# A change to a kernel

A Trainium2 kernel in raw Bass. Each change is traced through the code before it is run; then its result is given, and at the end why.

## The inputs

From the reference program:

~~~python
kernel_name = 'mk_gnn_resnorm_d2_gnn_r8_b1e5bc'
~~~

The reference program's inputs, by name, type and shape:

~~~text
x: float32 [6250, 128]
src: int32 [106250]
dst: int32 [106250]
edge_attr_64: float32 [106250, 64]
edge_weight: float32 [106250]
L0_gnn_w1: float32 [128, 128]
L0_gnn_w2: float32 [128, 128]
L0_gnn_a: float32 [1, 128]
L1_gnn_We1: float32 [64, 128]
L1_gnn_be1: float32 [128]
L1_gnn_We2: float32 [128, 128]
L1_gnn_be2: float32 [128]
L1_gnn_Wt: float32 [1, 128]
L1_gnn_bt: float32 [128]
L1_gnn_Wn1: float32 [256, 128]
L1_gnn_bn1: float32 [128]
L1_gnn_Wn2: float32 [128, 128]
L1_gnn_bn2: float32 [128]
~~~

## The kernel

This version passes the check below. Parts that the changes do not touch are left out, as marked.

~~~python
from contextlib import ExitStack
import concourse.bass as bass
from concourse import mybir
ALU = mybir.AluOpType
ACT = mybir.ActivationFunctionType
F32 = mybir.dt.float32
BF16 = mybir.dt.bfloat16
I32 = mybir.dt.int32
P = 128
C = 128
NODES = 6250
EDGES = 106250
HEADS = 8
HC = C // HEADS
DC = HEADS + 1
EC = 64
NB = -(-NODES // P)
NCH = 7
NC = NB // NCH
QE = 512
NQ = -(-EDGES // QE)
QP = NQ // 2
TAIL = EDGES - (NQ - 1) * QE
GQ, GT = 3, 12
NG = -(-NQ // GQ)
RG = 4
LASTQ = NQ - (NG - 1) * GQ
W = 64
NP = 6400
HALO = 2
BT = GT + 2 * HALO
LT_TILES = (NG - 1) * GT + BT
NO_NODE = 30000
BIG = float(2 ** 100)
EPS = 1e-5
RB = 4
assert NCH * NC == NB and 2 * QP == NQ and NQ % RB == 0
def is_int(v):
    return isinstance(v, int)
def need(eng, sem, value):
    if is_int(value) and value <= 0:
        return
    eng.wait_ge(sem, value)
def build(nc, x, src, dst, attr, ew, w1, w2, a, We1, be1, We2, be2, Wt, bt, Wn1, bn1, Wn2, bn2,
          hi_d, y_d, rel_d, scan_d, out):
    with ExitStack() as ctx:
        def sb(name, shape, dt=F32):
            return ctx.enter_context(nc.sbuf_tensor(name, shape, dt))
        def sem(name):
            return ctx.enter_context(nc.semaphore(name))
        T = sb("T", [P, 2 * NB, 3, C], BF16)
        acc = sb("acc", [P, 2, NP])
        L = sb("L", [P, RG, BT * HEADS])
        G = sb("G", [P, RG, GT * C])
# ... lines 55 to 58 left out
        V = sb("V", [P, GQ, QE])
        E = sb("E", [P, GQ, QE])
# ... lines 61 to 65 left out
        R3 = sb("R3", [P, P])
        R4 = sb("R4", [P, P])
        XM = sb("XM", [P, P])
        EXT = sb("EXT", [P, P])
        EXs = sb("EXs", [P, GT, DC])
        R64 = sb("R64", [P, NQ * 4])
        IDX = sb("IDX", [P, NQ * 4], I32)
        idx = sb("idx", [P, RG, GT], I32)
        baseR = sb("baseR", [1, NQ], I32)
        tabR = sb("tabR", [1, NQ], I32)
        ident = sb("ident", [P, P])
        down = sb("down", [P, P])
        up = sb("up", [P, P])
        iotaI = sb("iotaI", [P, W], I32)
        iotaF = sb("iotaF", [P, W])
        pI = sb("pI", [P, 1], I32)
        pF = sb("pF", [P, 1])
        Aw = sb("Aw", [P, HEADS])
        cols = sb("cols", [P, 8])
        W12 = sb("W12", [P, 2 * C])
        wE1 = sb("wE1", [EC, C])
        wE2 = sb("wE2", [P, C])
        wN1 = sb("wN1", [P, 2, C])
        wN2 = sb("wN2", [P, C])
        bn1B = sb("bn1B", [P, C])
        bn2R = sb("bn2R", [1, C])
        st = sb("st", [P, NCH, 6])
        mv = sb("mv", [P, 2, NCH, 2])
        ve = sb("ve", [P, 2, NCH])
        sd = sb("sd", [P, 2, NCH])
        rs = sb("rs", [P, 2, NCH])
        nm = sb("nm", [P, 2, NCH])
        rd = sb("rd", [P, NCH, HEADS])
        TF = T[:, :, :, :].rearrange("p b k c -> p (b k c)").bitcast(F32)
        xN = TF[:, 0:NB * C].rearrange("p (b c) -> p b c", b=NB)
        xT = acc[:, 0, :]
        oh2 = acc[:, 1, 0:2 * QE]
        hjr = acc[:, 1, 2 * QE:2 * QE + 4 * 2 * C].rearrange("p (r b c) -> p r b c", r=4, b=2)
        D4i = G[0:QP, 0, 0:2 * QE].bitcast(I32).rearrange("p (k e) -> p k e", k=2)
        S4i = G[0:QP, 1, 0:2 * QE].bitcast(I32).rearrange("p (k e) -> p k e", k=2)
        D4 = G[0:QP, 2, 0:2 * QE].rearrange("p (k e) -> p k e", k=2)
        S4 = msg[0:QP, 0:2 * QE].rearrange("p (k e) -> p k e", k=2)
        DR = V[0:QP, 0:2, :]
        DS = oh2[0:QP, 0:2 * QE].rearrange("p (k e) -> p k e", k=2)
        P4i = E[0:QP, 0:2, :].bitcast(I32)
        D128 = Dbc[0:QP, 0, 0:2 * QE].rearrange("p (k e) -> p k e", k=2)
        B64i = sb("B64i", [QP, 2], I32)
        B64 = sb("B64", [QP, 2])
        front = oh[0:HALO, 0:P]
        back = oh[0:16, P:2 * P]
        hiS = G[:, 3, 0:8 * C].rearrange("p (r b c) -> p r b c", r=4, b=2)
        X1 = TF[:, 0:NB * C].rearrange("p (b c) -> p b c", b=NB)
        T2 = TF[:, NB * C:3 * NB * C]
        CW = NCH * C
        def chunk_buffers(at):
            return [T2[:, (at + i) * CW:(at + i + 1) * CW].rearrange("p (b c) -> p b c", b=NCH) for i in range(2)]
        xc = chunk_buffers(0)
        xs = chunk_buffers(2)
        yS = chunk_buffers(4)
        x1T = T2[:, 6 * CW:7 * CW]
        T3 = T2[:, 7 * CW:2 * NB * C]
        Yb = T3[:, 0:RB * QE].rearrange("p (r c) -> p r c", r=RB)
        ewB = T3[:, RB * QE:2 * RB * QE].rearrange("p (r c) -> p r c", r=RB)
        atB = T3[:, 2 * RB * QE:2 * RB * QE + RB * 4 * EC].rearrange("p (r c) -> p r c", r=RB)
        atS = msg[0:EC, 0:QE]
        r1S = msg[:, QE:2 * QE]
        twS = G[:, 0, 0:QE]
        efS = G[:, 0, QE:2 * QE]
        zS = G[:, 1, 0:QE]
        hS = G[:, 1, QE:2 * QE]
        ohB = G[:, 2, 0:4 * W]
        accH = acc[:, 0, :]
        accD = acc[0:DC, 1, :]
        ps = [ctx.enter_context(nc.psum_tensor(f"ps{i}", [P, 512], F32)) for i in range(8)]
        s_w = sem("weights_loaded")
        s_col = sem("columns_loaded")
        s_x = sem("x_loaded")
        s_fill = sem("fills_done")
        s_e = sem("edge_lists_loaded")
        s_row = sem("base_row_loaded")
        s_own = sem("vector_steps")
        s_tab = sem("block_columns_made")
        s_c = sem("constants_made")
        s_c2 = sem("constants_step")
        s_p = sem("prologue_vector_steps")
        s_xt = sem("x_transposed")
        s_xtc = sem("x_transposed_copied")
        s_hh = sem("projections_ready")
        s_hic = sem("hi_copied")
        s_h1 = sem("hj_first_parts")
        s_hr = sem("hj_remainders")
        s_h2 = sem("hj_second_parts")
        s_h3 = sem("hj_third_parts")
        s_odd = sem("odd_blocks_copied")
        s_hw = [sem(f"hi_written_{i}") for i in range(4)]
        s_et = sem("edge_lists_transposed")
        s_etc = sem("edge_lists_copied")
        s_sw = sem("scan_lists_written")
        s_zero = sem("accumulators_cleared")
        s_idx = sem("indices_staged")
        s_g = [[sem(f"rows_gathered_{i}_{j}") for j in range(GQ)] for i in range(RG)]
        s_db = [sem(f"block_destinations_loaded_{i}") for i in range(RG)]
        s_ds = [sem(f"scan_destinations_loaded_{i}") for i in range(RG)]
        s_ohT = sem("block_onehots_ready")
        s_u = sem("sums_ready")
        s_v = sem("scaled_sums_ready")
        s_lk = sem("leaky_ready")
        s_log = sem("logits_ready")
        s_lc = sem("logits_copied")
        s_lt = sem("logits_transposed")
        s_lx = sem("links_spread")
        s_mask = sem("links_ready")
        s_r1 = sem("first_scan_done")
        s_sh1 = sem("carry_down_ready")
        s_r2 = sem("second_scan_done")
        s_r3 = sem("third_scan_done")
        s_sh2 = sem("carry_up_ready")
        s_r4 = sem("fourth_scan_done")
        s_xm = sem("max_subtracted")
        s_exp = sem("exponentials_ready")
        s_ext = sem("exponentials_transposed")
        s_exs = sem("exponentials_copied")
        s_oh = sem("window_onehots_ready")
        s_msg = sem("messages_ready")
        s_agg = sem("aggregates_ready")
        s_acc = sem("aggregates_added")
        s_m = {n: sem("mid_" + n) for n in ("gT", "dmax", "rd", "gat", "xs", "st", "mv", "ve", "sd", "rs", "nm",
                                            "x1", "xT", "xTc", "y", "ys", "cl")}
        s_mx = [sem(f"mid_x_loaded_{i}") for i in range(2)]
        s_yw = [sem(f"y_written_{i}") for i in range(2)]
        s_gy = [sem(f"y_gathered_{i}") for i in range(RB)]
        s_at = [sem(f"attributes_loaded_{i}") for i in range(RB)]
        s_ew = [sem(f"edge_weights_loaded_{i}") for i in range(RB)]
        s_b = {n: sem("edge_" + n) for n in ("at", "atc", "h1", "r1", "ef", "tw", "efs", "z", "zs", "h", "oh",
                                             "agg", "acc", "idx", "cl")}
        s_f = {n: sem("last_" + n) for n in ("o", "xs", "st", "mv", "ve", "sd", "rs", "nm", "x1")}
        s_out = [sem(f"output_written_{i}") for i in range(2)]
        s_passed = {n: sem("waits_passed_" + n) for n in ("sp", "pool", "pe")}
        ctx.enter_context(nc.allow_non_contiguous_dma(reason="a few hundred words in all"))
        block = ctx.enter_context(nc.Block())
        def pair_of(pair, part, blocks):
            flat = T[:, :, :, :].rearrange("p b k c -> p b (k c)")
            if is_int(pair):
                return flat[:, 4 * pair:4 * pair + 2 * blocks:2, part * C:(part + 1) * C]
            return flat[:, bass.ds(4 * pair, blocks, 2), part * C:(part + 1) * C]
        def passed(eng, name):
            eng.sem_inc(s_passed[name], 1)
        def quads(g):
            return LASTQ if is_int(g) and g == NG - 1 else GQ
        def run_steps(eng, step):
            for g in range(RG):
                step(g, g % RG, g // RG)
            turns = (NG - 1 - RG) // RG - 1
            with eng.Fori(0, turns) as k:
                for i in range(RG):
                    step(RG * k + RG + i, i, k + 1)
            for g in range(RG + RG * turns, NG + 2):
                step(g, g % RG, g // RG)
        def stage(g, lag):
            if is_int(g):
                return g - lag if 0 <= g - lag < NG else None
            return g - lag
        def later(q, lag):
            if is_int(q):
                return q - lag if 0 <= q - lag < NQ else None
            return q - lag
        def slot(r, k, lag):
            d = r - lag
            return d % RB, k + d // RB
        def run_edges(eng, edge):
            for q in range(2 * RB):
                edge(q, q % RB, q // RB)
            with eng.Fori(2, NQ // RB - 1) as k:
                for r in range(RB):
                    edge(k * RB + r, r, k)
            for q in range(NQ - RB, NQ + 4):
                edge(q, q % RB, q // RB)
        @block.sync
        def _(sp):
            sp.dma_start(W12[:, 0:C], w1).then_inc(s_w, 16)
            sp.dma_start(W12[:, C:2 * C], w2).then_inc(s_w, 16)
            FB = NB - 1
            for c in range(NC):
                b1 = min((c + 1) * NCH, FB)
                sp.dma_start(xN[:, c * NCH:b1, :],
                             x[c * NCH * P:b1 * P, :].rearrange("(b p) c -> p b c", p=P)).then_inc(s_x, 16)
            sp.wait_ge(s_fill, 10)
            sp.dma_start(xN[0:NODES - FB * P, FB, :], x[FB * P:NODES, :]).then_inc(s_x, 16)
            for lst, t in ((dst, D4i), (src, S4i)):
                sp.dma_start(t[:, 0, :], lst[0:QP * QE].rearrange("(p e) -> p e", e=QE)).then_inc(s_e, 16)
                sp.dma_start(t[0:QP - 1, 1, :],
                             lst[QP * QE:(NQ - 1) * QE].rearrange("(p e) -> p e", e=QE)).then_inc(s_e, 16)
                sp.dma_start(t[QP - 1:QP, 1, 0:TAIL],
                             lst[(NQ - 1) * QE:EDGES].rearrange("(p e) -> p e", p=1)).then_inc(s_e, 16)
            sp.dma_start(P4i[0:1, 0, 1:QE], dst[0:QE - 1].rearrange("(p e) -> p e", p=1)).then_inc(s_e, 16)
            sp.dma_start(P4i[1:QP, 0, :],
                         dst[QE - 1:QP * QE - 1].rearrange("(p e) -> p e", e=QE)).then_inc(s_e, 16)
            sp.dma_start(P4i[0:QP - 1, 1, :],
                         dst[QP * QE - 1:(NQ - 1) * QE - 1].rearrange("(p e) -> p e", e=QE)).then_inc(s_e, 16)
            sp.dma_start(P4i[QP - 1:QP, 1, 0:TAIL + 1],
                         dst[(NQ - 1) * QE - 1:EDGES].rearrange("(p e) -> p e", p=1)).then_inc(s_e, 16)
            sp.dma_start(baseR[:, :], dst[0:(NQ - 1) * QE + 1:QE].rearrange("(p q) -> p q", p=1)).then_inc(s_row, 16)
            for i, v in enumerate((a.rearrange("o c -> (o c)"), be1, be2, Wt.rearrange("o c -> (o c)"), bt)):
                sp.dma_start(cols[:, i:i + 1], v.rearrange("(c o) -> c o", o=1)).then_inc(s_col, 16)
            sp.dma_start(wE1[:, :], We1).then_inc(s_col, 16)
            sp.dma_start(wE2[:, :], We2).then_inc(s_col, 16)
            sp.dma_start(wN1[:, :, :], Wn1.rearrange("(k p) c -> p k c", p=P)).then_inc(s_col, 16)
            sp.dma_start(wN2[:, :], Wn2).then_inc(s_col, 16)
            sp.dma_start(bn1B[:, :], bn1.rearrange("(o c) -> o c", o=1).to_broadcast([P, C])).then_inc(s_col, 16)
            sp.dma_start(bn2R[:, :], bn2.rearrange("(o c) -> o c", o=1)).then_inc(s_col, 16)
            sp.wait_ge(s_p, 1)
            H0 = HALO * P
            sp.dma_start(scan_d[0:H0].rearrange("(p e) -> p e", e=P), front).then_inc(s_sw, 16)
            sp.dma_start(scan_d[H0 + NQ * QE:H0 + NQ * QE + 16 * P].rearrange("(p e) -> p e", e=P),
                         back).then_inc(s_sw, 16)
            for k in range(2):
                at = k * QP * QE
                sp.dma_start(scan_d[H0 + at:H0 + at + QP * QE].rearrange("(p e) -> p e", e=QE),
                             DS[:, k, :]).then_inc(s_sw, 16)
                sp.dma_start(rel_d[at:at + QP * QE].rearrange("(p e) -> p e", e=QE),
                             D128[:, k, :]).then_inc(s_sw, 16)
            with sp.Fori(0, NB // 8) as k:
                for r in range(4):
                    sp.wait_ge(s_hic, 4 * k + r + 1)
                    sp.dma_start(hi_d[bass.ds((k * 8 + r * 2) * P, 2 * P), :].rearrange("(b p) c -> p b c", p=P),
                                 hiS[:, r, :, :]).then_inc(s_hw[r], 16)
            sp.wait_ge(s_hic, NB // 2 + 1)
            sp.dma_start(hi_d[(NB - 1) * P:NB * P, :], hiS[:, 0, 0, :]).then_inc(s_hw[0], 16)
            sp.wait_ge(s_h3, NB // 2 + 1)
            sp.dma_start(T[0:W, 1:2 * NB:2, :, :], T[W:P, 0:2 * NB:2, :, :]).then_inc(s_odd, 16)
            sp.dma_start(T[W:P, 1:2 * NB - 1:2, :, :], T[0:W, 2:2 * NB:2, :, :]).then_inc(s_odd, 16)
            sp.wait_ge(s_sw, 16 * 6)
            def step(g, s, n):
                f = stage(g, 0)
                if f is not None:
                    need(sp, s_ohT, GQ * (f - RG + 1))
                    cnt = quads(f) * QE
                    sp.dma_start(Dbc[:, s, 0:cnt],
                                 rel_d[bass.ds(f * (GQ * QE), cnt)].rearrange("(o e) -> o e", o=1)
                                 .to_broadcast([P, cnt])).then_inc(s_db[s], 16)
                    need(sp, s_lx, f - RG + 1)
                    passed(sp, "sp")
                    sp.dma_start(Dsc[:, s, :], bass.AP(scan_d.tensor, f * (GT * P), [[P, BT], [1, P + 1]])
                                 ).then_inc(s_ds[s], 16)
            run_steps(sp, step)
            sp.wait_ge(s_acc, 2 * NQ)
            def load_x(c):
                if c >= NC:
                    return
                need(sp, s_m["xs"], c - 1)
                b1 = min((c + 1) * NCH, FB)
                if b1 < (c + 1) * NCH:
                    sp.dma_start(xc[c % 2][0:NODES - FB * P, NCH - 1, :], x[FB * P:NODES, :]).then_inc(s_mx[c % 2], 16)
                sp.dma_start(xc[c % 2][:, 0:b1 - c * NCH, :],
                             x[c * CW:b1 * P, :].rearrange("(b p) c -> p b c", p=P)).then_inc(s_mx[c % 2], 16)
            load_x(0)
            load_x(1)
            for c in range(NC):
                sp.wait_ge(s_m["ys"], c + 1)
                sp.dma_start(y_d[c * CW:(c + 1) * CW, :].rearrange("(b p) c -> p b c", p=P),
                             yS[c % 2]).then_inc(s_yw[c % 2], 16)
                load_x(c + 2)
            def load(q, r, last=False):
                need(sp, s_b["at"], q - RB + 1)
                need(sp, s_b["tw"], q - RB + 1)
                if not last:
                    sp.dma_start(atB[:, r, :].rearrange("p (t c) -> p t c", c=EC),
                                 attr[bass.ds(q * QE, QE), :].rearrange("(t p) c -> p t c", p=P)).then_inc(s_at[r], 16)
                    sp.dma_start(ewB[:, r, :], ew[bass.ds(q * QE, QE)].rearrange("(o e) -> o e", o=1)
                                 .to_broadcast([P, QE])).then_inc(s_ew[r], 16)
                    return
                full = TAIL // P
                e0 = q * QE
                sp.wait_ge(s_b["cl"], 1)
                sp.dma_start(atB[:, r, 0:full * EC].rearrange("p (t c) -> p t c", c=EC),
                             attr[e0:e0 + full * P, :].rearrange("(t p) c -> p t c", p=P)).then_inc(s_at[r], 16)
                sp.dma_start(atB[0:TAIL - full * P, r, full * EC:(full + 1) * EC],
                             attr[e0 + full * P:EDGES, :]).then_inc(s_at[r], 16)
                sp.dma_start(ewB[:, r, 0:TAIL], ew[e0:EDGES].rearrange("(o e) -> o e", o=1)
                             .to_broadcast([P, TAIL])).then_inc(s_ew[r], 16)
            for q in range(RB):
                load(q, q)
            with sp.Fori(0, NQ // RB - 2) as k:
                for r in range(RB):
                    load(k * RB + RB + r, r)
            for q in range(NQ - RB, NQ):
                load(q, q % RB, q == NQ - 1)
            for c in range(NC):
                sp.wait_ge(s_f["x1"], c + 1)
                b1 = min((c + 1) * NCH, FB)
                sp.dma_start(out[c * CW:b1 * P, :].rearrange("(b p) c -> p b c", p=P),
                             yS[c % 2][:, 0:b1 - c * NCH, :]).then_inc(s_out[c % 2], 16)
            last = yS[(NC - 1) % 2]
            sp.dma_start(out[FB * P:NODES, :], last[0:NODES - FB * P, NCH - 1, :]).then_inc(s_out[(NC - 1) % 2], 16)
            sp.wait_ge(s_out[0], 16 * ((NC + 1) // 2 + NC % 2))
            sp.wait_ge(s_out[1], 16 * (NC // 2 + 1 - NC % 2))
        @block.gpsimd
        def _(pool):
            pool.memset(ident[:, :], 0.0).then_inc(s_c2, 1)
            pool.memset(down[:, :], 0.0).then_inc(s_c2, 1)
            pool.memset(up[:, :], 0.0).then_inc(s_c2, 1)
            pool.memset(Aw[:, :], 1.0).then_inc(s_c2, 1)
            pool.memset(X16[:, :], 1.0).then_inc(s_c2, 1)
            pool.iota(iotaI[:, :], [[1, W]], base=0, channel_multiplier=0).then_inc(s_c2, 1)
            pool.iota(pI[:, :], [[1, 1]], base=0, channel_multiplier=1).then_inc(s_c2, 1)
            pool.wait_ge(s_c2, 7)
            for m, off in ((ident, 0), (down, HEADS), (up, -HEADS)):
                pool.affine_select(out=m[:, :], in_=m[:, :], compare_op=ALU.not_equal, fill=1.0, base=off,
                                   pattern=[[-1, P]], channel_multiplier=1).then_inc(s_c, 1)
            pool.affine_select(out=Aw[:, :], in_=Aw[:, :], compare_op=ALU.is_ge, fill=0.0, base=0,
                               pattern=[[-HC, HEADS]], channel_multiplier=1).then_inc(s_c2, 1)
            pool.affine_select(out=X16[:, :], in_=X16[:, :], compare_op=ALU.is_ge, fill=0.0, base=0,
                               pattern=[[1, P]], channel_multiplier=-HEADS).then_inc(s_c2, 1)
            pool.wait_ge(s_c2, 9)
            pool.affine_select(out=X16[:, :], in_=X16[:, :], compare_op=ALU.is_ge, fill=0.0, base=HEADS - 1,
                               pattern=[[-1, P]], channel_multiplier=HEADS).then_inc(s_c, 1)
            pool.affine_select(out=Aw[:, :], in_=Aw[:, :], compare_op=ALU.is_ge, fill=0.0, base=HC - 1,
                               pattern=[[HC, HEADS]], channel_multiplier=-1).then_inc(s_c, 1)
            for i in range(4):
                pool.wait_ge(s_hw[i], 16 * (NB // 8 + (i == 0)))
            pool.wait_ge(s_etc, 16)
            pool.wait_ge(s_sw, 16 * 6)
            def step(g, s, n):
                f = stage(g, 0)
                if f is None:
                    return
                pool.wait_ge(s_idx, f + 1)
                need(pool, s_msg, f - RG + 1)
                passed(pool, "pool")
                for t in range(quads(f) * 4):
                    pool.indirect_dma_start(
                        out=G[:, s, t * C:(t + 1) * C], out_offset=None, in_=hi_d[:, :],
                        in_offset=bass.IndirectOffsetOnAxis(ap=idx[:, s, t:t + 1], axis=0)).then_inc(s_g[s][t // 4], 16)
            run_steps(pool, step)
            pool.wait_ge(s_yw[0], 16 * ((NC + 1) // 2))
            pool.wait_ge(s_yw[1], 16 * (NC // 2))
            def gather_y(q, r):
                pool.wait_ge(s_b["idx"], q + 1)
                need(pool, s_b["zs"], q - RB + 1)
                passed(pool, "pool")
                for t in range(4):
                    pool.indirect_dma_start(
                        out=Yb[:, r, t * C:(t + 1) * C], out_offset=None, in_=y_d[:, :],
                        in_offset=bass.IndirectOffsetOnAxis(ap=idx[:, r, t:t + 1], axis=0)).then_inc(s_gy[r], 16)
            for q in range(RB):
                gather_y(q, q)
            with pool.Fori(0, NQ // RB - 1) as k:
                for r in range(RB):
                    gather_y(k * RB + RB + r, r)
        U = ps[0:3]
        Lp, LTp, EXp, AG = ps[3], ps[4], ps[5], ps[6:8]
        shp = EXp[:, P:P + 2]
        @block.scalar
        def _(act):
            for c in range(NC):
                act.wait_ge(s_xt, c + 1)
                for i, w_ in ((0, 4), (1, 3)):
                    act.activation(xT[:, c * CW + i * 512:c * CW + i * 512 + w_ * P], ps[i][:, 0:w_ * P],
                                   ACT.Copy).then_inc(s_xtc, 1)
            def second_part(pair, r, blocks=2):
                act.wait_ge(s_hr, pair + 1)
                act.activation(pair_of(pair, 1, blocks), hjr[:, r, 0:blocks, :], ACT.Copy).then_inc(s_h2, 1)
            def first_parts(pair, r, k, blocks=2):
                act.wait_ge(s_hh, pair + 1)
                need(act, s_hw[r], 16 * k)
                src_ = ps[2 + r][:, 0:blocks * 2 * C].rearrange("p (b h c) -> p b h c", b=blocks, h=2)
                act.activation(hiS[:, r, 0:blocks, :], src_[:, :, 0, :], ACT.Copy).then_inc(s_hic, 1)
                act.activation(pair_of(pair, 0, blocks), src_[:, :, 1, :], ACT.Copy).then_inc(s_h1, 1)
            for r in range(4):
                first_parts(r, r, 0)
                if r:
                    second_part(r - 1, r - 1)
            with act.Fori(1, NB // 8) as k:
                for r in range(4):
                    first_parts(4 * k + r, r, k)
                    second_part(4 * k + r - 1, (r - 1) % 4)
            first_parts(NB // 2, 0, NB // 8, 1)
            second_part(NB // 2 - 1, 3)
            second_part(NB // 2, 0, 1)
            def stage_idx(f, s):
                cnt = quads(f) * 4
                act.activation(idx[:, s, 0:cnt], IDX[:, bass.ds(f * GT, cnt)], ACT.Copy).then_inc(s_idx, 1)
            act.wait_ge(s_etc, 16)
            for f in range(RG):
                stage_idx(f, f)
            def step(g, s, n):
                f, b, p = stage(g, 0), stage(g, 1), stage(g, 2)
                nq = quads(f) if f is not None else 0
                def scaled(j):
                    if j >= nq:
                        return
                    act.wait_ge(s_u, f * GQ + j + 1)
                    need(act, s_lk, (f - 1) * GQ + j + 1)
                    act.activation(V[:, j, :], U[j][:, :], ACT.Copy, scale=0.3).then_inc(s_v, 1)
                def keep(of, at, j):
                    if of is None or j >= quads(of):
                        return
                    act.wait_ge(s_log, of * GQ + j + 1)
                    logit = Lp[:, j * 32:(j + 1) * 32]
                    half = HALO * HEADS
                    if j == 0 and (not is_int(of) or of):
                        act.activation(L[:, (at - 1) % RG, BT * HEADS - half:BT * HEADS], logit[:, 0:half], ACT.Copy)
                    if j == GQ - 1:
                        act.activation(L[:, (at + 1) % RG, 0:half], logit[:, half:2 * half], ACT.Copy)
                    act.activation(L[:, at, half + j * 32:half + (j + 1) * 32], logit, ACT.Copy).then_inc(s_lc, 1)
# ... lines 471 to 477 left out
                if b is not None:
                    act.wait_ge(s_lx, b + 1)
                    need(act, s_r4, b)
                    act.activation(link[:, :], LTp[:, P:2 * P + 1], ACT.Copy, scale=BIG).then_inc(s_mask, 1)
                keep(b, (s - 1) % RG, 2)
                scaled(1)
# ... lines 484 to 493 left out
            def scale_rows(c, S, src_x, dst_x):
                act.wait_ge(S["nm"], c + 1)
                for i in range(NCH):
                    ins = act.activation(dst_x[:, i, :], src_x[:, i, :], ACT.Identity,
                                         bias=nm[:, c % 2, i:i + 1], scale=rs[:, c % 2, i:i + 1])
                ins.then_inc(S["x1"], 1)
            def deviation(c, S):
                act.wait_ge(S["ve"], c + 1)
                act.activation(sd[:, c % 2, :], ve[:, c % 2, :], ACT.Sqrt).then_inc(S["sd"], 1)
# ... lines 503 to 512 left out
            def stage_b(q, r):
                act.activation(idx[:, r, 0:4], IDX[:, bass.ds(q * 4, 4)], ACT.Copy).then_inc(s_b["idx"], 1)
            for q in range(RB):
                stage_b(q, q)
# ... lines 517 to 540 left out
        def _(dve):
            steps = [0]
            def settled(ins):
                steps[0] += 1
                ins.then_inc(s_own, 1)
                dve.wait_ge(s_own, steps[0])
# ... lines 547 to 556 left out
            dve.memset(EXs[:, :, 0:1], 1.0).then_inc(s_fill, 1)
            dve.wait_ge(s_c, 5)
            dve.wait_ge(s_c2, 7)
            dve.tensor_copy(iotaF[:, :], iotaI[:, :])
            dve.tensor_copy(pF[:, :], pI[:, :])
            dve.wait_ge(s_col, 16 * 11)
            dve.tensor_scalar(Aw[:, :], Aw[:, :], cols[:, 0:1], None, ALU.mult)
            dve.wait_ge(s_row, 16)
            settled(dve.tensor_scalar(tabR[:, :], baseR[:, :], -W, None, ALU.bitwise_and))
            dve.tensor_scalar(tabR[:, :], tabR[:, :], 3.0 * C / W, None, ALU.mult).then_inc(s_tab, 1)
            dve.wait_ge(s_e, 16 * 10)
            dve.tensor_copy(D4[:, :, :], D4i)
# ... lines 569 to 580 left out
            def remainder(pair, r, blocks=2):
                dve.wait_ge(s_h1, pair + 1)
                hj = ps[2 + r][:, 0:blocks * 2 * C].rearrange("p (b h c) -> p b h c", b=blocks, h=2)[:, :, 1, :]
                dve.tensor_tensor(hjr[:, r, 0:blocks, :], hj, pair_of(pair, 0, blocks),
                                  ALU.subtract).then_inc(s_hr, 1)
            def third_part(pair, r, blocks=2):
                dve.wait_ge(s_h2, pair + 1)
                dve.tensor_tensor(pair_of(pair, 2, blocks), hjr[:, r, 0:blocks, :], pair_of(pair, 1, blocks),
                                  ALU.subtract).then_inc(s_h3, 1)
            for r in range(4):
                remainder(r, r)
                if r:
                    third_part(r - 1, r - 1)
            with dve.Fori(1, NB // 8) as k:
                for r in range(4):
                    remainder(4 * k + r, r)
# ... lines 597 to 604 left out
            def block_onehot(f, s, n, j):
                if j == 0:
                    dve.wait_ge(s_db[s], 16 * (n + 1))
                need(dve, s_u, (f - 1) * GQ + j + 1)
                dve.tensor_scalar(ohT[:, j, :], Dbc[:, s, j * QE:(j + 1) * QE], pF[:, 0:1], None,
                                  ALU.is_equal).then_inc(s_ohT, 1)
            for j in range(GQ):
                block_onehot(0, 0, 0, j)
            def step(g, s, n):
# ... lines 614 to 616 left out
                def leaky(j):
                    if j >= nq:
                        return
                    dve.wait_ge(s_v, f * GQ + j + 1)
                    need(dve, s_log, (f - 1) * GQ + j + 1)
                    dve.tensor_tensor(E[:, j, :], U[j][:, :], V[:, j, :], ALU.max).then_inc(s_lk, 1)
                def add(j):
                    if p is None or j >= quads(p):
                        return
                    dve.wait_ge(s_agg, p * GQ + j + 1)
                    need(dve, s_acc, 2 * (p * GQ + j))
                    base = dve.value_load(baseR[0:1, bass.ds(p * GQ + j, 1)], min_val=0, max_val=NODES - 1)
                    w_ = acc[:, 0, bass.ds(base, W)]
                    dve.tensor_tensor(w_, AG[j % 2][:, 0:W], w_, ALU.add).then_inc(s_acc, 1)
                    w_ = accD[:, bass.ds(base, W)]
                    dve.tensor_tensor(w_, AG[j % 2][0:DC, W:2 * W], w_, ALU.add).then_inc(s_acc, 1)
                def nxt(j):
                    if j < nxq:
                        block_onehot(nx, (s + 1) % RG, n + (s + 1) // RG, j)
# ... lines 636 to 648 left out
                if b is not None:
                    dve.wait_ge(s_mask, b + 1)
                    dve.wait_ge(s_lt, b + 1)
                    dve.tensor_tensor_scan(R1[:, :], link[:, 0:P], LTp[:, 0:P], -1e30, ALU.add,
                                           ALU.max).then_inc(s_r1, 1)
                leaky(2)
                add(0)
                if b is not None:
                    dve.wait_ge(s_sh1, b + 1)
                    dve.tensor_tensor_scan(R2[:, :], link[:, 0:P], LTp[:, 0:P], shp[:, 0:1], ALU.add,
                                           ALU.max).then_inc(s_r2, 1)
                    dve.wait_ge(s_r2, b + 1)
# ... lines 661 to 664 left out
                if b is not None:
# ... lines 666 to 669 left out
                    need(dve, s_exp, b)
                    dve.tensor_tensor(XM[:, :], LTp[:, 0:P], R4[:, :], ALU.subtract).then_inc(s_xm, 1)
                add(2)
                if b is not None:
                    need(dve, s_agg, GQ * b)
                    cnt = quads(b) * 4
                    dve.tensor_tensor(oh[:, 0:cnt * W].rearrange("p (t n) -> p t n", n=W),
                                      iotaF[:, :].unsqueeze(1).to_broadcast([P, cnt, W]),
                                      R64[:, bass.ds(b * GT, cnt)].unsqueeze(2).to_broadcast([P, cnt, W]),
                                      ALU.is_equal).then_inc(s_oh, 1)
            run_steps(dve, step)
            def moments(c, S):
                dve.wait_ge(S["xs"], c + 1)
                for i in range(NCH):
                    ins = dve.bn_stats(st[:, i, :], xs[c % 2][:, i, :])
                ins.then_inc(S["st"], 1)
                dve.wait_ge(S["st"], c + 1)
                need(dve, S["x1"], c - 1)
                for i in range(NCH):
                    ins = dve.bn_aggr(mv[:, c % 2, i, :], st[:, i, :])
                ins.then_inc(S["mv"], 1)
                dve.wait_ge(S["mv"], c + 1)
                dve.tensor_scalar(ve[:, c % 2, :], mv[:, c % 2, :, 1], EPS, None, ALU.add).then_inc(S["ve"], 1)
            def factors(c, S):
                dve.wait_ge(S["sd"], c + 1)
                dve.reciprocal(rs[:, c % 2, :], sd[:, c % 2, :]).then_inc(S["rs"], 1)
                dve.wait_ge(S["rs"], c + 1)
                dve.scalar_tensor_tensor(out=nm[:, c % 2, :], in0=mv[:, c % 2, :, 0], scalar=-1.0,
                                         in1=rs[:, c % 2, :], op0=ALU.mult, op1=ALU.mult).then_inc(S["nm"], 1)
            BANKS = ((0, 4), (4, NCH - 4))
# ... lines 700 to 733 left out
            def edge(q, r, k):
                g4, z, e = later(q, 4), later(q, 3), later(q, 2)
                t = later(q, 0)
                if g4 is not None:
                    dve.wait_ge(s_b["agg"], g4 + 1)
                    need(dve, s_b["acc"], g4)
                    base = dve.value_load(baseR[0:1, bass.ds(g4, 1)], min_val=0, max_val=NODES - 1)
                    w_ = accH[:, bass.ds(base, W)]
                    dve.tensor_tensor(w_, ps[4][:, 0:W], w_, ALU.add).then_inc(s_b["acc"], 1)
                if z is not None:
# ... lines 744 to 749 left out
                    dve.tensor_tensor(ohB.rearrange("p (t n) -> p t n", n=W),
                                      iotaF[:, :].unsqueeze(1).to_broadcast([P, 4, W]),
                                      R64[:, bass.ds(z * 4, 4)].unsqueeze(2).to_broadcast([P, 4, W]),
                                      ALU.is_equal).then_inc(s_b["oh"], 1)
                if e is not None:
# ... lines 755 to 781 left out
        def _(pe):
            pe.wait_ge(s_c, 5)
            pe.wait_ge(s_x, 16 * (NC + 1))
            for c in range(NC):
                need(pe, s_xtc, 2 * c)
                for i in range(NCH):
                    ins = pe.transpose(ps[i // 4][:, (i % 4) * P:(i % 4 + 1) * P], xN[:, c * NCH + i, :],
                                       ident[:, :])
                ins.then_inc(s_xt, 1)
            pe.wait_ge(s_p, 1)
            for i in range(16):
                lst, k, j = i // 8, i // 4 % 2, i % 4
                need(pe, s_etc, i - 1)
                pe.transpose(ps[6 + i % 2][:, 0:QP], (DR, S4)[lst][:, k, j * P:(j + 1) * P],
                             ident[0:QP, 0:QP]).then_inc(s_et, 1)
            pe.wait_ge(s_xtc, 2 * NC)
            pe.wait_ge(s_fill, 10)
            pe.wait_ge(s_w, 32)
            for b in range(NB):
# ... lines 801 to 804 left out
                ins = pe.matmul(ps[2 + r][:, c0:c0 + 2 * C], xT[:, b * C:(b + 1) * C], W12[:, :],
                                start=True, stop=True)
                if b % 2 == 1 or b == NB - 1:
                    ins.then_inc(s_hh, 1)
            pe.wait_ge(s_hr, NB // 2 + 1)
            def step(g, s, n):
                f, b, p = stage(g, 0), stage(g, 1), stage(g, 2)
                nq = quads(f) if f is not None else 0
                def sums(j):
                    if j >= nq:
                        return
                    pe.wait_ge(s_g[s][j], 64 * (n + 1))
                    q = f * GQ + j
                    pe.wait_ge(s_ohT, q + 1)
                    need(pe, s_lk, (f - 1) * GQ + j + 1)
                    col = pe.value_load(tabR[0:1, bass.ds(q, 1)], min_val=0, max_val=(2 * NB - 1) * 3 * C)
                    for i in range(4):
                        t = 4 * j + i
                        pe.matmul(U[j][:, i * P:(i + 1) * P], G[:, s, t * C:(t + 1) * C], ident[:, :],
                                  is_transpose=True, start=(i == 0), stop=False, skip_group_check=True)
                    for part in range(3):
                        ins = pe.matmul(U[j][:, :], flatT[:, bass.ds(col + part * C, C)], ohT[:, j, :],
                                        start=False, stop=(part == 2), skip_group_check=True)
                    ins.then_inc(s_u, 1)
                def logits(of, j):
                    if of is None or j >= quads(of):
                        return
                    pe.wait_ge(s_lk, of * GQ + j + 1)
                    need(pe, s_lc, of * GQ + j)
                    for i in range(4):
                        c0 = j * 32 + i * HEADS
                        ins = pe.matmul(Lp[:, c0:c0 + HEADS], E[:, j, i * P:(i + 1) * P], Aw[:, :],
                                        start=True, stop=True)
                    ins.then_inc(s_log, 1)
                def aggregate(j):
                    if p is None or j >= quads(p):
                        return
                    if j == 0:
                        pe.wait_ge(s_oh, p + 1)
                        pe.wait_ge(s_msg, p + 1)
                        pe.wait_ge(s_exs, p + 1)
                    need(pe, s_acc, 2 * (p * GQ + j - (j > 0)))
                    for i in range(4):
                        t = 4 * j + i
                        pe.matmul(AG[j % 2][:, 0:W], msg[:, t * C:(t + 1) * C], oh[:, t * W:(t + 1) * W],
                                  start=(i == 0), stop=(i == 3))
                    for i in range(4):
                        t = 4 * j + i
                        ins = pe.matmul(AG[j % 2][0:DC, W:2 * W], EXs[:, t, :],
                                        oh[:, t * W:(t + 1) * W], start=(i == 0), stop=(i == 3))
                    ins.then_inc(s_agg, 1)
                sums(0)
                if p is not None:
                    pe.wait_ge(s_exp, p + 1)
                    need(pe, s_msg, p)
                    pe.transpose(EXp[:, 0:P], EXT[:, :], ident[:, :]).then_inc(s_ext, 1)
                bs, bn_ = (s - 1) % RG, n + (s - 1) // RG
                if b is not None:
                    pe.wait_ge(s_ds[bs], 16 * (bn_ + 1))
                    need(pe, s_xm, b)
                    pe.matmul(LTp[:, P:2 * P + 1], X16[:, :], Dsc[:, bs, :], start=True, stop=True).then_inc(s_lx, 1)
                logits(b, 2)
                sums(1)
                logits(f, 0)
                sums(2)
                if b is not None:
                    last = is_int(b) and b == NG - 1
                    pe.wait_ge(s_lc, NQ if last else (b + 1) * GQ + 1)
                    pe.wait_ge(s_mask, b + 1)
                    pe.transpose(LTp[:, 0:P], L[:, bs, :], ident[:, :]).then_inc(s_lt, 1)
                aggregate(0)
                if b is not None:
                    pe.wait_ge(s_r1, b + 1)
                    need(pe, s_msg, b)
                    pe.matmul(shp[:, 0:1], down[:, :], R1[:, P - 1:P], start=True, stop=True).then_inc(s_sh1, 1)
                logits(f, 1)
                aggregate(1)
                if b is not None:
                    pe.wait_ge(s_r3, b + 1)
                    pe.matmul(shp[:, 1:2], up[:, :], R3[:, 0:1], start=True, stop=True).then_inc(s_sh2, 1)
                aggregate(2)
            pe.wait_ge(s_tab, 1)
            pe.wait_ge(s_odd, 32)
            flatT = T[:, :, :, :].rearrange("p b k c -> p (b k c)")
            run_steps(pe, step)
            pe.wait_ge(s_acc, 2 * NQ)
            def bank(first, i):
                return ps[first + i // 4][:, (i % 4) * P:(i % 4 + 1) * P]
            for c in range(NC + 1):
                if c < NC:
                    need(pe, s_m["gat"], c)
                    for i in range(NCH):
                        n0 = (c * NCH + i) * P
                        pe.transpose(bank(0, i), accH[:, n0:n0 + P], ident[:, :])
                        ins = pe.matmul(ps[6][:, i * DC:(i + 1) * DC], accD[:, n0:n0 + P], ident[0:DC, 0:DC],
                                        start=True, stop=True)
                    ins.then_inc(s_m["gT"], 1)
                if c >= 1:
                    pe.wait_ge(s_m["x1"], c)
                    need(pe, s_m["xTc"], 2 * (c - 1))
                    for i in range(NCH):
                        ins = pe.transpose(bank(2, i), X1[:, (c - 1) * NCH + i, :], ident[:, :])
                    ins.then_inc(s_m["xT"], 1)
                    pe.wait_ge(s_m["xTc"], 2 * c)
                    need(pe, s_m["ys"], c - 1)
                    for i in range(NCH):
                        ins = pe.matmul(bank(4, i), x1T[:, i * C:(i + 1) * C], wN1[:, 0, :], start=True, stop=True)
                    ins.then_inc(s_m["y"], 1)
            def edge(q, r, k):
                g4, z, e, h, t = (later(q, lag) for lag in (4, 3, 2, 1, 0))
                if g4 is not None:
                    pe.wait_ge(s_b["h"], g4 + 1)
                    pe.wait_ge(s_b["oh"], g4 + 1)
                    need(pe, s_b["acc"], g4)
                    for i in range(4):
                        ins = pe.matmul(ps[4][:, 0:W], hS[:, i * C:(i + 1) * C], ohB[:, i * W:(i + 1) * W],
                                        start=(i == 0), stop=(i == 3))
                    ins.then_inc(s_b["agg"], 1)
                if z is not None:
                    pe.wait_ge(s_b["efs"], z + 1)
                    need(pe, s_b["zs"], z)
                    for i in range(4):
                        ins = pe.matmul(ps[3][:, i * C:(i + 1) * C], efS[:, i * P:(i + 1) * P], wN1[:, 1, :],
                                        start=True, stop=True)
                    ins.then_inc(s_b["z"], 1)
                if e is not None:
                    pe.wait_ge(s_b["r1"], e + 1)
                    need(pe, s_b["efs"], e)
                    pe.matmul(ps[2][:, :], wE2[:, :], r1S, start=True, stop=True).then_inc(s_b["ef"], 1)
                if h is not None:
                    pe.wait_ge(s_b["atc"], h + 1)
                    need(pe, s_b["r1"], h)
                    pe.matmul(ps[1][:, :], wE1[:, :], atS, start=True, stop=True).then_inc(s_b["h1"], 1)
                if t is not None:
                    last = is_int(t) and t == NQ - 1
                    pe.wait_ge(s_at[r], 16 * (k + 1) + 16 * last)
                    need(pe, s_b["atc"], t)
                    passed(pe, "pe")
                    for i in range(4):
                        ins = pe.transpose(ps[0][0:EC, i * P:(i + 1) * P], atB[:, r, i * EC:(i + 1) * EC],
                                           ident[:, :])
                    ins.then_inc(s_b["at"], 1)
            run_edges(pe, edge)
            pe.wait_ge(s_b["acc"], NQ)
            for c in range(NC):
                need(pe, s_f["xs"], c - 1)
                for i in range(NCH):
                    n0 = (c * NCH + i) * P
                    pe.matmul(bank(2 * (c % 2), i), accH[:, n0:n0 + P], wN2[:, :], start=True, stop=False)
                    ins = pe.matmul(bank(2 * (c % 2), i), accD[0:1, n0:n0 + P], bn2R[:, :], start=False, stop=True)
                ins.then_inc(s_f["o"], 1)
_INS = ["x", "src", "dst", "edge_attr_64", "edge_weight", "L0_gnn_w1", "L0_gnn_w2", "L0_gnn_a", "L1_gnn_We1",
        "L1_gnn_be1", "L1_gnn_We2", "L1_gnn_be2", "L1_gnn_Wt", "L1_gnn_bt", "L1_gnn_Wn1", "L1_gnn_bn1",
        "L1_gnn_Wn2", "L1_gnn_bn2"]
def kernel(**inputs):
    import numpy as np
    import concourse.bacc as bacc
    from concourse.bass_utils import run_bass_kernel_spmd as run
    nc = bacc.Bacc("TRN2", target_bir_lowering=False, num_devices=1)
    arrays, args = {}, []
    for name in _INS:
        v = np.ascontiguousarray(inputs[name])
        arrays[f"in_{name}"] = v
        args.append(nc.dram_tensor(f"in_{name}", v.shape, mybir.dt.from_np(v.dtype), kind="ExternalInput").ap())
    hi_d = nc.dram_tensor("hi_rows", (NB * P, C), F32, kind="Internal").ap()
    y_d = nc.dram_tensor("y_rows", (NB * P, C), F32, kind="Internal").ap()
    rel_d = nc.dram_tensor("block_destinations", (NQ * QE,), BF16, kind="Internal").ap()
    scan_d = nc.dram_tensor("scan_destinations", (HALO * P + NQ * QE + 16 * P,), F32, kind="Internal").ap()
    out = nc.dram_tensor("out", (NODES, C), F32, kind="ExternalOutput").ap()
    build(nc, *args, hi_d, y_d, rel_d, scan_d, out)
    r = run(nc, [arrays], core_ids=[0])
    return r.results[0]["out"]
~~~

## The check

Each version is built for the chip and then run in the instruction-level simulator with its race detector on. The run must end, and the outputs must be finite and agree with the reference within bounds. A version can fail by a data race, a semaphore race, a deadlock, NaN or inf, wrong values, a read of memory that it has not written, or a refusal by the build. The simulator fills memory that was never written with NaN and refuses most reads of bytes that still belong to an earlier tile.

## Change 1, to the kernel above

~~~diff
--- before.py
+++ after.py
@@ -140,6 +140,7 @@
         s_w = sem("weights_loaded")
         s_col = sem("columns_loaded")
         s_x = sem("x_loaded")
+        s_own2 = sem("own2")
         s_fill = sem("fills_done")
         s_e = sem("edge_lists_loaded")
         s_row = sem("base_row_loaded")
@@ -381,6 +382,10 @@
                                pattern=[[-1, P]], channel_multiplier=HEADS).then_inc(s_c, 1)
             pool.affine_select(out=Aw[:, :], in_=Aw[:, :], compare_op=ALU.is_ge, fill=0.0, base=HC - 1,
                                pattern=[[HC, HEADS]], channel_multiplier=-1).then_inc(s_c, 1)
+            pool.wait_ge(s_c, 5)
+            pool.indirect_dma_start(out=hi_d[:, :], out_offset=bass.IndirectOffsetOnAxis(ap=pI[:, 0:1], axis=0),
+                                    in_=ident[:, :], in_offset=None).then_inc(s_own2, 16)
+            pool.wait_ge(s_own2, 16)
             for i in range(4):
                 pool.wait_ge(s_hw[i], 16 * (NB // 8 + (i == 0)))
             pool.wait_ge(s_etc, 16)
@@ -884,6 +889,11 @@
                     pe.matmul(shp[:, 1:2], up[:, :], R3[:, 0:1], start=True, stop=True).then_inc(s_sh2, 1)
                 aggregate(2)
             pe.wait_ge(s_tab, 1)
+            flag = pe.value_load(baseR[0:1, 0:1], min_val=0, max_val=NODES - 1)
+            with pe.If(flag > 0):
+                pe.matmul(LTp[:, 0:P], ident[:, :], ident[:, :], start=True, stop=True)
+            with pe.Else():
+                pe.wait_ge(s_tab, 1)
             pe.wait_ge(s_odd, 32)
             flatT = T[:, :, :, :].rearrange("p b k c -> p (b k c)")
             run_steps(pe, step)
~~~

### Trace

1. The hunks:
   - Hunk 1 adds semaphore `s_own2`.
   - Hunk 2 adds on gpsimd a wait `s_c` >= 5, an indirect scatter of `ident` into `hi_d` indexed by `pI[:, 0:1]` with +16 on `s_own2`, and a wait for 16.
   - Hunk 3 adds on PE a `value_load` of `baseR[0:1, 0:1]`, an If with a matmul into `LTp[:, 0:P]` (bank `ps[4]`), and an Else with a wait on `s_tab`.

2. Semaphore budget and counting. The printed `sem(...)` calls come to about 134, against the 256 on the core, of which some are reserved; one more likely fits. `s_own2` has one incrementer, the scatter, and one wait at its full 16, which the DMA page gives as the point at which all data has landed. No other instruction touches it.

3. Does gpsimd block on its own `pool.wait_ge(s_c, 5)`? The `affine_select` loop increments `s_c` three times, then `X16` and `Aw` add one each: 5. All five are queued before the wait, so it passes. The instructions on either side of the added lines are the `Aw` select and the `s_hw` waits.

4. Scatter operands. `pI` is written by `pool.iota(pI...)` under `s_c2`, and `pool.wait_ge(s_c2, 7)` covers all seven of the first instructions. `ident` is written by memset and by the first select; the memset is inside the 7 and the select inside the 5 of `s_c`. The offsets are p = 0..127, unique, and `hi_d` has NB*P = 49*128 = 6272 rows, so they are in bounds. Both sides are F32 with 128 columns. gpsimd is the engine for indirect DMA. Reads of initialised, finished bytes: closed by those two waits.

5. Who else writes `hi_d` rows 0..127? In the sync block, at k=0, r=0: `sp.wait_ge(s_hic, 4 * k + r + 1)`, that is 1, then `sp.dma_start(hi_d[bass.ds((k * 8 + r * 2) * P, 2 * P), :]...)`, rows 0..255, with +16 on `s_hw[0]`. A middle trip, k=3, r=2, writes rows 3584..3839; the last write covers rows 6144..6271. Only the first overlaps the scatter's 128 rows.

6. Is the scatter ordered before that write? The sync write needs `s_hic` >= 1, from `first_parts(0, 0, 0)` on ACT. That needs `s_hh` >= 1 from PE, whose earlier waits are `s_c` 5, `s_x`, `s_xtc`, `s_p`, `s_etc`, `s_fill` and `s_w`. The gpsimd contribution among them is `s_c` 5, raised before the scatter is issued. `s_own2` is waited on by gpsimd alone. After the scatter, gpsimd increments nothing until the steps that hold the gathers, which come after `pool.wait_ge(s_hw[i], ...)`. No chain runs from scatter completion to the sync write.

7. Is the opposite order held, with the sync write finished before the scatter? The waits on `s_hw[i]` stand after the scatter, so they order only the gathers. Before it are only `s_c2` 7 and 9 and `s_c` 5. Neither direction holds. The two DMAs come from different queues, and the DMA page says that nothing orders DMAs across the 16 engines except a wait on the completion semaphore. So there are two unordered writes to the same DRAM rows. The likely timing puts the scatter far earlier, since sync's first write follows the transposes and projections, so the final bytes would probably be correct; the missing edge remains all the same.

8. The gathers: they follow both `pool.wait_ge(s_own2, 16)` and `s_hw`, so they read landed data from both writers. The only open matter there is which writer came last.

9. PE hunk. `baseR` arrives under `s_row`; DVE waits `s_row` 16 and then raises `s_tab`, and PE waits `s_tab` 1 just before the load. That read is ordered. The Else wait for `s_tab` 1 is already met, so neither branch can hang.

10. Can the matmul into `ps[4]` meet a reader? `ps[4]` is `ps[2 + r]` for r=2 in the projections. `pe.wait_ge(s_hr, NB // 2 + 1)` = 25 covers every `remainder` read, and each of those waited on `s_h1`, which ACT raises on its second read of the bank, after the first in a strict FIFO. The next ACT reader of `LTp` waits on `s_lx`, later on PE. The next `LTp[:, 0:P]` write is PE's own transpose, and PE writes land in issue order. The operands are F32 `ident` in SBUF, 128 columns, within one bank. This hunk changes no value that is read.

11. Weighing: hunks 1 and 3 close. Hunk 2 leaves a write-write conflict on `hi_d` rows 0..127 between the gpsimd scatter and the first sync store, with no semaphore path in either direction on any schedule. The race detector is expected to report it. The residual chance of a pass lies in whether the detector follows an indirectly addressed DRAM write, because the values would likely survive. Forecast: a data race.

Verdict before the run: it fails with a data race (chance of passing: 10 in 100).

### Result

The version failed with a data race.

~~~text
RaceCondition: Single-core race (core 0)
WRITE(hi_rows) without proper synchronization with prior op WRITE(hi_rows) that updates own2 to 16, but this WRITE only waited on own2 >= 0. Both are SDMA packets (numbered per (queue, engine) ring, over the whole run, in the order their producers registered them): prior is packet #0 on SWDGE queue 0 (qPoolDynamic) engine 0; current is packets on HWDGE queue of SP (qSPDynamicHW) engines 0,1,2,3,4,5,6,7,8,9,10,11,12,13,14,15 (#38 on engine 0): different DMA queues, and nothing but a waited semaphore orders packets across queues. Remedy: wait the earlier DMA's semaphore before issuing the later  [cut]
Prior Instruction I-441 :  PL DMACopy out=[dt.float32@hi_rows_set:[[128, 6272], [1, 128]]] in=[dt.float32@ident_set:[[128, 128], [1, 128]], dt.int32@pI_set:[[1, 128], [1, 1]], R[Pool_last_index_439]] queue=qPoolDynamic mode=Copy oob_is_err=True cce_op=AluOpType.bypass single_packet=False ant_dge_precooked=False  update:S[own2]+=16
Current Instruction I-110 :  SP DMACopy out=[dt.float32@hi_rows_set:R[SP_tmp_108][[128, 128], [16384, 2], [1, 128]], R64[SP_bcreg1_lo:SP_bcreg1_hi]] in=[dt.float32@G_set+4608:[[6144, 128], [128, 2], [1, 128]], R64[SP_bcreg1_lo:SP_bcreg1_hi]] queue=qSPDynamicHW mode=Copy oob_is_err=True cce_op=AluOpType.bypass single_packet=False ant_dge_precooked=True  update:S[hi_written_0]+=16
~~~

## Trying a fix

Steps 6 and 7 found this fault. Prior I-441 is the scatter with `own2` +16; current I-110 is the SP store with `hi_written_0`, which waited for `own2` >= 0. The repair must put `s_own2` >= 16 before the first store, so real rows land last.

~~~diff
--- before.py
+++ after.py
@@ -286,4 +286,5 @@
                 sp.dma_start(rel_d[at:at + QP * QE].rearrange("(p e) -> p e", e=QE),
                              D128[:, k, :]).then_inc(s_sw, 16)
+            sp.wait_ge(s_own2, 16)
             with sp.Fori(0, NB // 8) as k:
                 for r in range(4):
~~~

The wait stands once before the loop, so every SP store to `hi_d` follows the landed scatter, even if its output counts as all 6272 rows. The scatter needs only gpsimd's own `s_c2` and `s_c` counts, so no waiting cycle arises, and the loop counts stay unchanged. The remaining risk is a second fault hidden in the PE branch or its matmul into `LTp`; steps 9 and 10 speak against it. Chance of passing: 92 in 100.

The patched version passed the check.

The run confirms that `sp.wait_ge(s_own2, 16)` removes the race and that the check finds no second fault with the PE branch in place; a run takes only the side of the branch that `flag` selects. The patched version was not run on a chip. The patch cures the fault and keeps the whole change. It gives up the overlap of the scatter with SP's first store and all that SP issues after it. ACT could wait instead, before its first `first_parts`, because `s_hic` gates that store.

## Why change 1 failed

The deciding rule is in the Trainium skill's DMA page: nothing orders DMAs across the 16 engines by itself, and the ordering a kernel author has is an awaited completion semaphore. Before the change, SP alone wrote `hi_d`, each row once, and the gathers waited for `s_hw`, so no two writes met there.

A chip is exposed too: a late scatter would leave identity rows where the gathers read projections. Timing makes that unlikely (not run).

The trace in hindsight. Steps 5 to 7 decided it, and they hold. Recounted: 134 existing semaphores, 49*128 = 6272 rows, first row 3584 at k=3, r=2, and 25 for `s_hr`. The result settles the doubt in step 11: the checker does follow a DRAM write addressed through an index, listing it over all 6272 rows. The likely surviving values of step 7 stay untested, since the run stopped at the race. Hunk 3, closed in steps 9 and 10, also stands in the patched version, which passed.

To carry over. When a DMA write to a DRAM buffer is added, look for a completion wait that orders it against every other DMA access to the same rows, in one direction or the other. Sharing a queue does not replace that wait for an access that comes after a write. A wait on the issuing engine orders what that engine does afterwards, and what other engines do only once they have waited, directly or through a chain, on an increment it makes after that wait.
